# A change to a kernel

A Trainium2 kernel in raw Bass for eight cores. Each change is traced through the code before it is run; then its result is given, and at the end why.

## The inputs

The reference program's inputs, by name, type and shape, before any split over the cores:

~~~text
L0_attn_x: float32 [8, 256, 256]
L0_attn_wq: float32 [256, 2048]
L0_attn_wk: float32 [256, 2048]
L0_attn_wv: float32 [256, 2048]
L0_attn_conv_q: float32 [4, 2048]
L0_attn_conv_k: float32 [4, 2048]
L0_attn_conv_v: float32 [4, 2048]
L0_attn_wfa: float32 [256, 128]
L0_attn_wfb: float32 [128, 16]
L0_attn_wb: float32 [256, 16]
L0_attn_wga: float32 [256, 128]
L0_attn_wgb: float32 [128, 2048]
L0_attn_a_log: float32 [16]
L0_attn_dt_bias: float32 [16]
L0_attn_o_norm_w: float32 [128]
L0_attn_wo: float32 [2048, 256]
L0_attn_ln1_w: float32 [256]
L0_attn_ln2_w: float32 [256]
L0_attn_w_gate: float32 [256, 1024]
L0_attn_w_up: float32 [256, 1024]
L0_attn_w_down: float32 [1024, 256]
L0_ffn_router_w: float32 [256, 8]
L0_ffn_Wa: float32 [8, 256, 128]
L0_ffn_Wb: float32 [8, 128, 256]
~~~

## The kernel

This version passes the check below. Parts that the changes do not touch are left out, as marked.

~~~python
from contextlib import ExitStack
import concourse.bass as bass
from concourse import mybir
F32 = mybir.dt.float32
F32R = mybir.dt.float32r
U32 = mybir.dt.uint32
ALU = mybir.AluOpType
ACT = mybir.ActivationFunctionType
AX = mybir.AxisListType
LOG_EXP = "natural_log_exp_and_others"
SILU = "silu_and_others"
CORES = 8
P = 128
T, D = 256, 256
KT = D // P
TT_ = T // P
# ... lines 17 to 23 left out
PER = 2
UNITS = H // PER
CH = PER * TT_
N = CH * P
WSLOTS = 4
OSLOTS = 2
# ... lines 30 to 43 left out
YSLOTS = 4
# ... lines 45 to 47 left out
def wait(eng, sem, value):
    if value > 0:
        eng.wait_ge(sem, value)
# ... lines 51 to 71 left out
    def wait(self, eng):
        eng.wait_ge(self.sem, self.count)
# ... lines 74 to 87 left out
def allocate(nc, ctx):
# ... lines 89 to 147 left out
    g.ident = sb("ident", [P, P])
    g.ident_r = sb("ident_r", [P, P], F32R)
    g.upto = sb("upto", [P, P])
    g.after = sb("after", [P, P])
# ... lines 152 to 156 left out
    g.onorm = sb("onorm", [P, 1])
# ... lines 158 to 160 left out
    g.gT = room[:].rearrange("p (u n) -> p u n", u=UNITS)
    g.router = sb("router", [P, KT, NE])
    room = sb("projections_or_mlp", [P, WSLOTS * 3 * KT * PER * DH])
# ... lines 164 to 167 left out
    g.wgb = sb("wgb", [LOW, WSLOTS, PER * DH])
    g.wo = sb("wo", [P, OSLOTS, PER, D])
# ... lines 170 to 201 left out
    g.Kd = sb("Kd", [P, UNITS, PER, DH])
# ... lines 203 to 207 left out
    g.Y = [sb(f"Y{i}", [P, CH, P]) for i in range(YSLOTS)]
    g.flat = [sb(f"flat{i}", [P, SUBS, SUB]) for i in range(YSLOTS)]
# ... lines 210 to 214 left out
    g.St = sb("St", [P, PER, DH])
    g.QS = sb("QS", [P, CH, DH])
    g.O = by_chunk(g.conv[2][:])
    g.OG = g.xnT[:].rearrange("p k t -> p (k t)")
    g.og_parts = [rounded("og_hi", "experts_or_gates", 0, [P, UNITS, N]), rounded("og_lo", "Pt", 0, [P, UNITS, N])]
    g.wo_hi = rounded("wo_hi", "qT", 0, [P, UNITS, PER, D])
    g.wo_lo = rounded("wo_lo", "wo", 0, [P, OSLOTS, PER, D])
# ... lines 222 to 238 left out
    g.bank = [ctx.enter_context(nc.psum_tensor(f"bank{i}", [P, N], F32)) for i in range(8)]
# ... lines 240 to 272 left out
def norm_vector(nc, dve, g, S, n, x):
    stats_vector(nc, dve, g, S, n, x, "f", g.f_stats, g.f_mv)
    dve.wait_ge(S("rstd"), n + 1)
    for t in range(TT_):
        nc.vector.tensor_scalar(g.xn[:, t, :], x[:, t, :], g.f_mv[:, t, 0:1], g.rstd[:, t:t + 1], ALU.subtract,
                                ALU.mult).then_inc(S("xn"), 1)
    nc.vector.tensor_tensor(g.q1[:], g.f_mv[:, :, 1], g.rstd[:], ALU.mult).then_inc(*g.v.next())
    g.v.wait(dve)
    nc.vector.tensor_tensor(g.q2[:], g.q1[:], g.rstd[:], ALU.mult).then_inc(*g.v.next())
    g.v.wait(dve)
    nc.vector.tensor_scalar(g.q3[:], g.q2[:], float(D), 1e-24, ALU.mult, ALU.max).then_inc(S("q3"), 1)
def router_vector(nc, dve, g, S, n):
# ... lines 285 to 293 left out
    nc.vector.tensor_tensor(g.diff[:], g.logits[:], g.top[:, :, 0:1].to_broadcast([P, TT_, NE]), ALU.subtract
# ... lines 295 to 300 left out
    nc.vector.tensor_tensor(g.diff2[:], g.diff[:], spread(g.rn[:, :], [P, TT_, NE]), ALU.mult
# ... lines 302 to 314 left out
    nc.vector.tensor_tensor(g.chosen[:], g.ex[:], g.hits[:], ALU.mult).then_inc(*g.v.next())
# ... lines 316 to 320 left out
    nc.vector.scalar_tensor_tensor(out=g.comb[:], in0=g.chosen[:], scalar=0.5,
                                   in1=spread(g.rtotal[:, :], [P, TT_, NE]), op0=ALU.mult, op1=ALU.mult
                                   ).then_inc(*g.v.next())
    g.v.wait(dve)
def weigh(nc, dve, g, S, n, e, x, out):
    dve.wait_ge(S("down"), n * NE + e + 1)
    for t in range(TT_):
        if e > 0:
            dve.wait_ge(S("weighed"), (n * NE + e - 1) * TT_ + t + 1)
        nc.vector.scalar_tensor_tensor(
            out=out[:, t, :], in0=down_bank(g, n, e)[:, t * D:(t + 1) * D], scalar=g.comb[:, t, e:e + 1],
            in1=(x if e == 0 else out)[:, t, :], op0=ALU.mult, op1=ALU.add).then_inc(S("weighed"), 1)
# ... lines 333 to 341 left out
def second_vector(nc, dve, g, S):
    norm_vector(nc, dve, g, S, 1, g.x2)
    dve.wait_ge(S("xn_hi"), 2)
    nc.vector.tensor_tensor(g.xn_parts[1], g.bank[0][:].rearrange("p (k t) -> p k t", k=KT),
                            g.xn_parts[0].bitcast(F32), ALU.subtract).then_inc(S("xn_lo"), 1)
# ... lines 347 to 369 left out
def first_scalar(nc, act, g, S):
    def hidden(p):
        act.wait_ge(S("up"), p + 1)
        nc.scalar.activation(g.first_hidden[p], g.bank[2 + p % 2][:], ACT.Copy).then_inc(S("hc"), 1)
    norm_scalar(nc, act, g, S, 0)
    act.wait_ge(S("xT"), 1)
    nc.scalar.activation(g.xnT[:, 0, :], g.bank[XT_BANKS[0]][:, 0:T], ACT.Copy).then_inc(S("xn_hi"), 1)
# ... lines 377 to 381 left out
def second_scalar(nc, act, g, S):
    norm_scalar(nc, act, g, S, 1)
    act.wait_ge(S("xT"), KT + 1)
    nc.scalar.activation(g.xn_parts[0].rearrange("p k t -> p (k t)"), g.bank[0][:], ACT.Copy).then_inc(S("xn_hi"), 1)
    length_scalar(nc, act, g, S, 1)
    def hidden(p):
        act.wait_ge(S("up"), PAIRS + p + 1)
        wait(act, S("hc_lo"), p - 1)
        nc.scalar.activation(g.hc[p % 2][:], g.bank[2 + p % 2][:], ACT.Copy)
        nc.scalar.activation(g.hidden[p][0], g.bank[2 + p % 2][:], ACT.Copy).then_inc(S("hc"), 1)
# ... lines 392 to 402 left out
def first_tensor(nc, pe, g, S):
    for k in range(KT):
        for t in range(TT_):
            pe.wait_ge(S("xn"), t + 1)
            last = nc.tensor.transpose(g.bank[XT_BANKS[k]][:, t * P:(t + 1) * P], g.xn[:, t, k * P:(k + 1) * P],
                                       g.ident[:])
        last.then_inc(S("xT"), 1)
    warm(nc, g, 2)
# ... lines 411 to 440 left out
def second_tensor(nc, pe, g, S):
    pe.wait_ge(S("xn"), 2 * TT_)
    for k in range(KT):
        for t in range(TT_):
            last = nc.tensor.transpose(g.bank[0][:, k * T + t * P:k * T + (t + 1) * P], g.xn[:, t, k * P:(k + 1) * P],
                                       g.ident[:])
    last.then_inc(S("xT"), 1)
    warm(nc, g, 7)
# ... lines 449 to 479 left out
def second_pool(nc, pool, g, S):
    for p in range(PAIRS):
        for second in range(2):
# ... lines 483 to 486 left out
            nc.gpsimd.tensor_tensor(parts[1], w, parts[0].bitcast(F32), ALU.subtract).then_inc(S("experts_split"), 1)
    for p in range(PAIRS):
        pool.wait_ge(S("hc"), PAIRS + p + 1)
        nc.gpsimd.tensor_tensor(g.hidden[p][1], g.hc[p % 2][:], g.hidden[p][0].bitcast(F32), ALU.subtract
                                ).then_inc(S("hc_lo"), 1)
def gates_vector(nc, dve, g, S):
# ... lines 493 to 502 left out
    for t in range(TT_):
        nc.vector.tensor_scalar(g.xn[:, t, :], g.x1[:, t, :], g.a_mv[:, t, 0:1], g.both[:, t:t + 1],
                                ALU.subtract, ALU.mult).then_inc(S("hid"), 1)
    dve.wait_ge(S("rstd2"), 1)
    for t in range(TT_):
        nc.vector.tensor_scalar(g.res[:, t, :], g.x1[:, t, :], g.a_mv[:, t, 0:1], g.rstd2[:, t:t + 1],
                                ALU.subtract, ALU.mult)
# ... lines 510 to 515 left out
    nc.vector.tensor_scalar(g.zb[:], g.bank[4][:, TT_ * H:2 * TT_ * H].rearrange("p (t h) -> p t h", t=TT_), -1.0, 80.0,
                            ALU.mult, ALU.min).then_inc(S("zb"), 1)
# ... lines 518 to 522 left out
    nc.vector.scalar_tensor_tensor(out=g.decay[:].rearrange("p h t -> p t h"), in0=g.softplus[:], scalar=-1.0,
                                   in1=spread(g.ea[:, :], [P, TT_, H], 1), op0=ALU.mult, op1=ALU.mult
                                   ).then_inc(S("g"), 1)
def beta_vector(nc, dve, g, S):
# ... lines 527 to 531 left out
    nc.vector.tensor_scalar(g.neg_eg[:], g.eg[:], -1.0, None, ALU.mult)
def gates_scalar(nc, act, g, S):
# ... lines 534 to 543 left out
    for k in range(KT):
        last = nc.scalar.activation(g.hT[:, k, :], g.bank[0][:, k * T:(k + 1) * T], ACT.Copy, scale=g.ln1[:, k:k + 1])
    last.then_inc(S("hT"), 1)
    act.wait_ge(S("low"), 1)
    nc.scalar.activation(g.fa[:], g.bank[6][:, 0:T], ACT.Copy).then_inc(S("fa"), 1)
# ... lines 549 to 557 left out
def warm(nc, g, products, bank=7):
    for _ in range(products):
        nc.tensor.matmul(g.bank[bank][:, 0:P], g.ident[:], g.ident[:], start=True, stop=True)
def taps_tensor(nc, pe, g, S):
    pe.wait_ge(S("conv_in"), 48)
    for c in range(3):
        last = nc.tensor.transpose(g.bank[7][:, c * TAPS * H:(c + 1) * TAPS * H], g.conv_rows[:, c, :],
                                   g.ident[0:TAPS * H, 0:TAPS * H])
    last.then_inc(S("conv_T"), 1)
def gates_tensor(nc, pe, g, S):
    pe.wait_ge(S("taps_T"), 1)
    warm(nc, g, 18)
    for k in range(KT):
        for t in range(TT_):
            pe.wait_ge(S("hid"), t + 1)
            last = nc.tensor.transpose(g.bank[0][:, k * T + t * P:k * T + (t + 1) * P], g.xn[:, t, k * P:(k + 1) * P],
                                       g.ident[:])
    last.then_inc(S("hidT"), 1)
    warm(nc, g, 4)
    pe.wait_ge(S("hT"), 1)
    pe.wait_ge(S("small_in"), SMALL_LOADS * 16)
    for w, bank in ((g.wfa, 6), (g.wga, 5)):
        for k in range(KT):
            last = nc.tensor.matmul(g.bank[bank][:, 0:T], w[:, k, :], g.hT[:, k, :], start=(k == 0), stop=(k == KT - 1))
    last.then_inc(S("low"), 1)
def gate_products(nc, pe, g, S):
    for t in range(TT_):
        for k in range(KT):
            nc.tensor.matmul(g.bank[4][:, (TT_ + t) * H:(TT_ + t + 1) * H], g.hT[:, k, t * P:(t + 1) * P],
                             g.wbeta[:, k, :], start=(k == 0), stop=(k == KT - 1))
    pe.wait_ge(S("fa"), 1)
    for t in range(TT_):
        last = nc.tensor.matmul(g.bank[4][:, t * H:(t + 1) * H], g.fa[:, t * P:(t + 1) * P], g.wfb[:], start=True,
                                stop=True)
    last.then_inc(S("gates"), 1)
def decay_sums(nc, pe, g, S):
    pe.wait_ge(S("g"), 1)
    nc.tensor.matmul(g.bank[4][:, P:P + H * TT_], g.upto[:], g.decay[:].rearrange("p h t -> p (h t)"), start=True,
                     stop=True).then_inc(S("sums"), 1)
def decay_matrix(nc, pe, g, S, u):
    if u == 0:
        pe.wait_ge(S("gateT"), 1)
        pe.wait_ge(S("taps_T"), 1)
    pe.wait_ge(S("gm"), u + 1)
    wait(pe, S("Pt"), u - 1)
    bank = g.bank[6 + u % 2]
    nc.tensor.matmul(bank[:], g.after[:], g.gm[u % GM], start=True, stop=False)
    nc.tensor.matmul(bank[:], g.ident_r[:], spread(g.far_r[:, :], [P, CH, P], 1), start=False, stop=True
                     ).then_inc(S("D"), 1)
# ... lines 607 to 616 stand in the diff
    for c in range(CH):
        for q in (0, 2):
            last = nc.tensor.matmul(g.bank[1][sub(q + 1), c * SUB:(c + 1) * SUB], g.Lt[sub(q), a, c, sub(q + 1)],
                                    g.TT[sub(q), c, sub(0)], start=True, stop=True,
                                    tile_position=(q * SUB, (q + 1) * SUB))
    last.then_inc(S("F"), 1)
def turn_values(nc, pe, g, S, a):
    wait(pe, S("Vn"), a)
    for j in range(CH):
        last = nc.tensor.transpose(g.bank[0][:, j * P:(j + 1) * P], g.vT[:, a, j * P:(j + 1) * P], g.ident[:])
    last.then_inc(S("VT"), 1)
def finish_pairs(nc, pe, g, S, a):
    Y, bM = g.Y[a % YSLOTS], g.bank[1]
    pe.wait_ge(S(f"y_in{a % YSLOTS}"), (a // YSLOTS + 1) * 16 * SUBS)
    pe.wait_ge(S("F1"), a + 1)
    for c in range(CH):
        for q in (0, 2):
            nc.tensor.matmul(bM[sub(q), c * SUB:(c + 1) * SUB], g.F1[sub(q + 1), c, :], Y[sub(q + 1), c, sub(q + 1)],
                             start=True, stop=True, tile_position=((q + 1) * SUB, q * SUB))
        last = nc.tensor.matmul(bM[sub(1), (CH + c) * SUB:(CH + c + 1) * SUB], Y[sub(1), c, sub(1)],
                                g.F1[sub(1), c, :], start=True, stop=True, tile_position=(SUB, SUB))
    last.then_inc(S("X"), 1)
def merge_halves(nc, pe, g, S, a):
    pe.wait_ge(S("merged"), a + 1)
    for c in range(CH):
        last = nc.tensor.matmul(g.bank[1][LOW_HALF, c * 2 * SUB:(c + 1) * 2 * SUB], g.Lt[UP, a, c, LOW_HALF],
                                g.TT[UP, c, :], start=True, stop=True, tile_position=(0, 2 * SUB))
    last.then_inc(S("F'"), 1)
def finish_halves(nc, pe, g, S, a):
    pe.wait_ge(S("F2"), a + 1)
    for c in range(CH):
        last = nc.tensor.matmul(g.bank[1][UP, c * 2 * SUB:(c + 1) * 2 * SUB], g.F2[LOW_HALF, c, :],
                                g.Y[a % YSLOTS][LOW_HALF, c, LOW_HALF], start=True, stop=True,
                                tile_position=(2 * SUB, 0))
    last.then_inc(S("X'"), 1)
def copy_inverses(nc, act, g, S, u):
# ... lines 653 to 659 stand in the diff
    act.wait_ge(S("F"), a + 1)
    for q in (1, 3):
        last = nc.scalar.activation(g.F1[sub(q)], g.bank[1][sub(q), 0:CH * SUB].rearrange("p (c i) -> p c i", c=CH),
                                    ACT.Copy)
    last.then_inc(S("F1"), 1)
def copy_merged(nc, act, g, S, a):
    act.wait_ge(S("X"), a + 1)
    nc.scalar.activation(g.TT[sub(1), :, sub(0)],
                         g.bank[1][sub(1), CH * SUB:2 * CH * SUB].rearrange("p (c i) -> p c i", c=CH),
                         ACT.Copy, scale=-1.0)
    for q in (2, 0):
        last = nc.scalar.activation(g.Y[a % YSLOTS][sub(q), :, sub(q + 1)],
                                    g.bank[1][sub(q), 0:CH * SUB].rearrange("p (c i) -> p c i", c=CH), ACT.Copy,
                                    scale=-1.0)
        if q == 2:
            last.then_inc(S("merged"), 1)
def copy_lower_half(nc, act, g, S, a):
    act.wait_ge(S("F'"), a + 1)
    nc.scalar.activation(g.F2[LOW_HALF], g.bank[1][LOW_HALF, 0:CH * 2 * SUB].rearrange("p (c i) -> p c i", c=CH),
                         ACT.Copy).then_inc(S("F2"), 1)
def copy_halves(nc, act, g, S, a):
    act.wait_ge(S("X'"), a + 1)
    nc.scalar.activation(g.Y[a % YSLOTS][UP, :, LOW_HALF],
                         g.bank[1][UP, 0:CH * 2 * SUB].rearrange("p (c i) -> p c i", c=CH), ACT.Copy, scale=-1.0
                         ).then_inc(S("Y"), 1)
def cols(u):
    return slice(u * CH, (u + 1) * CH)
VECTOR_TAPS = (3, 3, 2)
def taps_done(u, c, steps=None):
    return u * sum(VECTOR_TAPS) + sum(VECTOR_TAPS[:c]) + (VECTOR_TAPS[c] if steps is None else steps)
def front_vector(nc, dve, g, S):
    def tap(u, c, step):
        s = step + TAPS - VECTOR_TAPS[c]
        if step == 0:
            dve.wait_ge(S("tap"), 3 * u + c + 1)
        else:
            dve.wait_ge(S("taps"), taps_done(u, c, step))
        for hh in range(PER):
            at = hh * T
            out = g.conv[c][:, at + s:at + T]
            last = nc.vector.scalar_tensor_tensor(
                out=out, in0=g.bank[c][:, at:at + T - s],
                scalar=g.taps[:, c * TAPS + TAPS - 1 - s, u * PER + hh:u * PER + hh + 1], in1=out, op0=ALU.mult,
# ... lines 703 to 710 left out
    def norm_beta(u):
        g.v.wait(dve)
        nc.vector.tensor_tensor(g.cs[:, cols(u)], g.rk[:, cols(u)],
                                g.beta[:].rearrange("p h t -> p (h t)")[:, cols(u)], ALU.mult).then_inc(*g.v.next())
    def lower(u):
# ... lines 716 to 718 left out
        for j in range(CH):
            last = nc.vector.scalar_tensor_tensor(
                out=g.Lt[:, u, j, :], in0=g.bank[5][:, j * P:(j + 1) * P], scalar=g.cs[:, u * CH + j:u * CH + j + 1],
                in1=g.Pt[:, u, j, :], op0=ALU.mult, op1=ALU.mult)
        last.then_inc(S("Lt"), 1)
    def scores(u):
        dve.wait_ge(S("KQ"), u + 1)
        dve.wait_ge(S("Kd"), u + 1)
        dve.wait_ge(S("Lt"), u + 1)
        nc.vector.tensor_tensor(g.Pt[:, u], by_chunk(g.bank[6][:]), g.Pt[:, u], ALU.mult).then_inc(S("QK"), 1)
# ... lines 729 to 757 left out
def front_scalar(nc, act, g, S):
    def tap(u, c):
        act.wait_ge(S("qkv"), 3 * u + c + 1)
        wait(act, S("qkv_silu"), 3 * (u - 1) + c + 1)
        for s, room in ((0, g.conv[c]), (1, g.second))[:TAPS - VECTOR_TAPS[c]]:
# ... lines 763 to 765 left out
            for hh in range(PER):
                at = hh * T
                last = nc.scalar.activation(room[:, at + s:at + T], g.bank[c][:, at:at + T - s], ACT.Copy,
                                            scale=g.taps[:, c * TAPS + TAPS - 1 - s, u * PER + hh:u * PER + hh + 1])
# ... lines 770 to 782 left out
    def keys(u):
        act.wait_ge(S("Pt"), u + 1)
        for i in range(PER):
            j = i * TT_
            last = nc.scalar.activation(g.Kd[:, u, i, :], g.bank[3][:, j * P:(j + 1) * P], ACT.Copy,
                                        scale=g.Pt[:, u, j, P - 1:P])
        last.then_inc(S("Kd"), 1)
# ... lines 790 to 792 left out
    def square_room(u):
        return by_chunk(g.gT[:, u, :]) if u < UNITS - 1 else by_chunk(g.conv[2][:])
    def gate(u):
        act.wait_ge(S("gate"), u + 1)
        wait(act, S("q2s"), u + (u < UNITS - 1))
        nc.scalar.activation(g.gT[:, u, :], g.bank[7][:], ACT.Silu).then_inc(S("gT"), 1)
# ... lines 799 to 838 left out
def front_tensor(nc, pe, g, S):
    def project(u, c):
        pe.wait_ge(S(f"unit_in{u % WSLOTS}"), (u // WSLOTS + 1) * 64)
        wait(pe, S("taps"), taps_done(u - 1, c))
        for hh in range(PER):
            for k in range(KT):
                last = nc.tensor.matmul(g.bank[c][:, hh * T:(hh + 1) * T],
                                        g.wqkv[:, u % WSLOTS, c, k, hh * DH:(hh + 1) * DH], g.hT[:, k, :],
                                        start=(k == 0), stop=(k == KT - 1))
        last.then_inc(S("qkv"), 1)
    def turn(u, bank, x, name):
        for j in range(CH):
            last = nc.tensor.transpose(bank[:, j * P:(j + 1) * P], x[:, u, j * P:(j + 1) * P], g.ident[:])
# ... lines 852 to 857 left out
    def gate(u):
        wait(pe, S("gT"), u)
        for hh in range(PER):
            last = nc.tensor.matmul(g.bank[7][:, hh * T:(hh + 1) * T], g.wgb[:, u % WSLOTS, hh * DH:(hh + 1) * DH],
                                    g.gateT[:], start=True, stop=True)
        last.then_inc(S("gate"), 1)
    project(0, 0)
    gate_products(nc, pe, g, S)
    project(0, 1)
    decay_sums(nc, pe, g, S)
    project(0, 2)
    for u in range(UNITS):
        decay_matrix(nc, pe, g, S, u)
    for r in range(1, UNITS + 1):
        front, u = r < UNITS, r - 1
        if front:
            project(r, 0)
        if r == 1:
            project(r, 1)
        pe.wait_ge(S("qkv_silu"), 3 * u + 2)
        wait(pe, S("k2"), u)
        wait(pe, S("Kd"), u)
# ... lines 880 to 882 left out
        if not front:
            gate(u)
            pe.wait_ge(S("taps"), taps_done(UNITS - 1, 1))
            turn_inverses(nc, pe, g, S, 0)
        if front and r > 1:
            project(r, 1)
# ... lines 889 to 898 left out
        if not front:
            turn_values(nc, pe, g, S, 0)
            finish_pairs(nc, pe, g, S, 0)
        if front:
            project(r, 2)
        if front:
            gate(u)
    pe.wait_ge(S("taps"), taps_done(UNITS - 1, 2))
    warm(nc, g, 4, 2)
    merge_halves(nc, pe, g, S, 0)
    warm(nc, g, 2, 2)
    finish_halves(nc, pe, g, S, 0)
    warm(nc, g, 2, 2)
def lb_slot(z):
    return z % 3
def vector_steps(z):
    return 2 * sum(SHARE[:z + 1])
def pool_steps(z):
    return 2 * sum(SUB - 1 - x for x in SHARE[:z + 1])
def invert(eng, ops, own, outer, g, S, z, j):
    Lb, Y = g.Lb[lb_slot(z)], g.Yb[:, z]
    if j == 0:
        eng.wait_ge(S(f"lb_in{lb_slot(z)}"), (z // 3 + 1) * 16 * SETS)
    elif j == SHARE[z]:
        eng.wait_ge(S("vector_inv"), vector_steps(z))
    width = j // SETS + 1
    shape = [P, width, SUB - 1 - j]
    terms = outer[:, 0:shape[1] * shape[2]].rearrange("b (x i) -> b x i", x=width)
    wait(eng, own.sem, own.count)
    ops.tensor_tensor(terms, spread(Lb[:, j, j + 1:], shape, 1), spread(Y[:, 0:width, j], shape), ALU.mult
                      ).then_inc(*own.next())
    own.wait(eng)
    ops.tensor_tensor(Y[:, 0:width, j + 1:], Y[:, 0:width, j + 1:], terms, ALU.subtract).then_inc(*own.next())
SPLIT_UNITS = UNITS - 2
def back_vector(nc, dve, g, S):
    turns = [(z, j) for z in range(BATCHES) for j in range(SHARE[z])]
    steps = Steps(S("vector_inv"))
    def some_steps(r, part):
        if r < len(ROUND_STEPS):
# ... lines 938 to 944 stand in the diff
            j = hh * TT_ + t
            last = nc.vector.scalar_tensor_tensor(
                out=g.res[:, t, :], in0=g.bank[6 + hh][:, t * D:(t + 1) * D],
                scalar=g.fo[:, p * CH + j:p * CH + j + 1], in1=g.res[:, t, :], op0=ALU.mult, op1=ALU.add)
            if t == TT_ - 1 or (p, hh) == (UNITS - 1, PER - 1):
                last.then_inc(S("added"), 1)
    for r in range(UNITS + 3):
        a, b, o, p = r, r - 1, r - 2, r - 3
        if 0 <= b < UNITS:
            dve.wait_ge(S("W0"), b + 1)
            wait(dve, S("Om"), b - 1)
# ... lines 956 to 972 stand in the diff
            dve.wait_ge(S("nk"), 1)
            wait(dve, S("W1"), a - 1)
# ... lines 975 to 980 stand in the diff
                last = nc.vector.scalar_tensor_tensor(
                    out=g.Vn[b % 2][:, j, :], in0=g.bank[3][:, j * DH:(j + 1) * DH],
# ... lines 983 to 989 stand in the diff
            dve.wait_ge(S("W1"), b + 1)
            nc.vector.tensor_tensor(half(g.U[b % 2], 1), half(by_chunk(g.bank[2][:]), 1),
                                    spread(g.cs[:, cols(b)].rearrange("p (b c) -> p b c", c=TT_)[:, :, 1],
                                           [P, PER, DH]), ALU.mult).then_inc(S("U1"), 1)
        if 0 <= o < UNITS:
            dve.wait_ge(S("so"), o + 1)
# ... lines 996 to 1010 stand in the diff
            dve.wait_ge(S("QSo"), b + 1)
            wait(dve, S("OT"), b)
            wait(dve, S("so"), b)
            nc.vector.tensor_tensor(g.O, by_chunk(g.bank[4][:]), g.QS[:], ALU.add).then_inc(S("O"), 1)
        some_steps(r, 3)
def key_lengths(nc, act, g, S):
    nc.scalar.preload_act_table_set(LOG_EXP)
    act.wait_ge(S("ssq"), UNITS)
    nc.scalar.activation(g.lnk[:], g.ssq[:], ACT.Ln).then_inc(*g.a.next())
    g.a.wait(act)
    nc.scalar.activation(g.nk[:], g.lnk[:], ACT.Exp, scale=0.5).then_inc(S("nk"), 1)
def back_scalar(nc, act, g, S):
    for r in range(1, UNITS + 2):
        a, b, o = r, r - 1, r - 2
        if a < UNITS:
            copy_pairs(nc, act, g, S, a)
        if a < UNITS:
            copy_merged(nc, act, g, S, a)
        if 0 <= b < UNITS:
            act.wait_ge(S("S"), b + 1)
            nc.scalar.activation(g.St[:], half(by_chunk(g.bank[2][:]), 1), ACT.Copy).then_inc(S("St"), 1)
        if a < UNITS:
            copy_lower_half(nc, act, g, S, a)
        if 0 <= o < SPLIT_UNITS:
            act.wait_ge(S("OG"), o + 1)
            nc.scalar.activation(g.og_parts[0][:, o, :], g.bank[5][:], ACT.Copy).then_inc(S("split_high"), 1)
        if 0 <= o < UNITS:
            act.wait_ge(S("O"), o + 1)
            for j in range(CH):
                last = nc.scalar.activation(g.vT[:, o, j * P:(j + 1) * P], g.O[:, j, :], ACT.Square,
                                            accum_out=g.so[:, o * CH + j:o * CH + j + 1])
            last.then_inc(S("so"), 1)
        if 0 <= b < UNITS:
            act.wait_ge(S("QSm"), b + 1)
            wait(act, S("O"), b)
            act.wait_ge(S("QS_blank"), 1)
            for j in (1, 3):
                last = nc.scalar.activation(g.QS[:, j, :], g.bank[4][:, j * DH:(j + 1) * DH], ACT.Copy,
                                            scale=g.eg[:, b * CH + j:b * CH + j + 1])
# ... lines 1050 to 1058 stand in the diff
            act.wait_ge(S("eo"), o + 1)
            nc.scalar.activation(g.lno[:, cols(o)], g.eo[:, cols(o)], ACT.Ln).then_inc(*g.a.next())
            g.a.wait(act)
# ... lines 1062 to 1068 stand in the diff
        if o == 0:
            pe.wait_ge(S("gT"), UNITS)
# ... lines 1071 to 1077 stand in the diff
                last = three_products(nc, out, lambda part, k: g.og_parts[part][:, o, j * P:(j + 1) * P],
                                      lambda part, k: (g.wo_hi[:, o], g.wo_lo[:, o % OSLOTS])[part][:, hh, :], 1)
# ... lines 1080 to 1091 stand in the diff
            pe.wait_ge(S("Vn"), b + 1)
            wait(pe, S("U1"), b)
            for j in (0, 2):
# ... lines 1095 to 1102 stand in the diff
            for j in range(CH):
                last = nc.tensor.transpose(g.bank[5][:, j * P:(j + 1) * P], g.O[:, j, :], g.ident[:])
# ... lines 1105 to 1128 stand in the diff
                    last = nc.tensor.matmul(bank[:, j * DH:(j + 1) * DH], x[:, b, j * P:(j + 1) * P], g.St[:, i, :],
                                            start=True, stop=True)
# ... lines 1131 to 1147 stand in the diff
        if carry:
            pe.wait_ge(S("U1"), b + 1)
            pe.wait_ge(S("QSo"), b + 1)
            if b == 0:
                pe.wait_ge(S("QK"), UNITS)
            for j in range(CH):
                last = nc.tensor.matmul(bO[:, j * DH:(j + 1) * DH], g.Pt[:, b, j, :], U[:, j, :], start=True, stop=True)
# ... lines 1155 to 1162 stand in the diff
        last = nc.vector.tensor_scalar(g.xn[:, t, :], g.res[:, t, :], g.rms2[:, t:t + 1], None, ALU.mult)
    last.then_inc(S("h2"), 1)
    nc.vector.tensor_tensor(g.x2[:], g.x1[:], g.res[:], ALU.add).then_inc(S("x12"), 1)
    for k in range(KT):
        dve.wait_ge(S("h2T"), k + 1)
        nc.vector.scalar_tensor_tensor(out=g.h_parts[1][:, k, :], in0=g.bank[(0, 6)[k]][:, 0:T],
                                       scalar=g.ln2[:, k:k + 1], in1=g.h_parts[0][:, k, :].bitcast(F32), op0=ALU.mult, op1=ALU.subtract
                                       ).then_inc(S("h2_lo"), 1)
    for p in range(NM // 2):
        dve.wait_ge(S("silu"), p + 1)
        dve.wait_ge(S("mup"), p + 1)
        nc.vector.tensor_tensor(g.act_m[p % 2][:], g.bank[3 + p % 2][:], g.act_g[p % 2][:], ALU.mult
                                ).then_inc(S("act_m"), 1)
        dve.wait_ge(S("act_hi"), p + 1)
        wait(dve, S("mdown"), p - 1)
        nc.vector.tensor_tensor(g.act_lo[p % 2], g.act_m[p % 2][:], g.act_hi[p % 2].bitcast(F32), ALU.subtract
                                ).then_inc(S("act_lo"), 1)
    dve.wait_ge(S("mdown"), NM // 2)
    dve.wait_ge(S("x12"), 1)
    nc.vector.tensor_tensor(g.x2[:], g.x2[:], by_tile(g.bank[5]), ALU.add).then_inc(S("x2"), 1)
    dve.wait_ge(S("x2"), 1)
def mlp_scalar(nc, act, g, S):
    for t in range(TT_):
        act.wait_ge(S("added"), UNITS * PER + t)
        last = nc.scalar.activation(g.act_g[0][:, t * D:(t + 1) * D], g.res[:, t, :], ACT.Square,
                                    accum_out=g.ms[:, t:t + 1])
    last.then_inc(S("ms"), 1)
    act.wait_ge(S("ms"), 1)
    nc.scalar.activation(g.lnm[:], g.ms[:], ACT.Ln, scale=1.0 / D, bias=EPS).then_inc(*g.a.next())
    g.a.wait(act)
    nc.scalar.activation(g.rms2[:], g.lnm[:], ACT.Exp, scale=-0.5).then_inc(S("rms2"), 1)
    nc.scalar.preload_act_table_set(SILU)
    act.wait_ge(S("h2x"), 1)
    for k in range(KT):
        nc.scalar.activation(g.h_parts[0][:, k, :], g.bank[(0, 6)[k]][:, 0:T], ACT.Copy, scale=g.ln2[:, k:k + 1]
                             ).then_inc(S("h2T"), 1)
    for p in range(NM // 2 + 1):
        if p < NM // 2:
            act.wait_ge(S("mgate"), p + 1)
            wait(act, S("act_m"), p - 1)
            nc.scalar.activation(g.act_g[p % 2][:], g.bank[1 + p % 2][:], ACT.Silu).then_inc(S("silu"), 1)
        if p > 0:
            act.wait_ge(S("act_m"), p)
            wait(act, S("mdown"), p - 2)
            nc.scalar.activation(g.act_hi[(p - 1) % 2], g.act_m[(p - 1) % 2][:], ACT.Copy).then_inc(S("act_hi"), 1)
    nc.scalar.preload_act_table_set(LOG_EXP)
def mlp_tensor(nc, pe, g, S):
    pe.wait_ge(S("added"), UNITS * PER + TT_ - 1)
    warm(nc, g, 6)
    pe.wait_ge(S("h2"), 1)
    for k in range(KT):
        for t in range(TT_):
            last = nc.tensor.transpose(g.bank[(0, 6)[k]][:, t * P:(t + 1) * P], g.xn[:, t, k * P:(k + 1) * P], g.ident[:])
# ... lines 1216 to 1218 left out
        for w, bank, sem, used in ((g.gate_parts, 1, "mgate", "silu"), (g.up_parts, 3, "mup", "act_m")):
# ... lines 1220 to 1247 left out
    warm(nc, g, 15)
def split_mlp(nc, pool, g, S):
# ... lines 1250 to 1252 left out
    for w, parts, units in ((g.w_gate, g.gate_parts, 0), (g.w_up, g.up_parts, UNITS // 2),
# ... lines 1254 to 1256 left out
        for i in range(PIECES):
            nc.gpsimd.tensor_copy(piece(parts[0], i), piece(w, i)).then_inc(*g.p.next())
            g.p.wait(pool)
            last = nc.gpsimd.tensor_tensor(piece(parts[1], i), piece(w, i), piece(parts[0], i).bitcast(F32),
                                           ALU.subtract)
        last.then_inc(S("mlp_split"), 1)
SMALL_LOADS = 4 + 2 + 2 * KT + 1
def program(nc, d):
    with ExitStack() as ctx:
        S = Semaphores(nc, ctx)
# ... lines 1267 to 1271 left out
        def _(sp):
# ... lines 1273 to 1283 left out
            sp.dma_start(g.onorm[:], d["o_norm_w"].rearrange("(p a) -> p a", a=1)).then_inc(S("small_in"), 16)
            for c, src in enumerate((d["conv_q"], d["conv_k"], d["conv_v"])):
                sp.dma_start(g.conv_rows[:, c, :], src.rearrange("t (h p) -> (t h) p", p=P)).then_inc(S("conv_in"), 16)
            def load_front(u):
                n = slice(u * PER * DH, (u + 1) * PER * DH)
# ... lines 1289 to 1291 left out
            def load_gate(u):
                sp.dma_start(g.wgb[:, u % WSLOTS, :], d["wgb"][:, u * PER * DH:(u + 1) * PER * DH]
                             ).then_inc(S(f"unit_in{u % WSLOTS}"), 16)
            def load_out(u):
                sp.dma_start(g.wo[:, u % OSLOTS], d["wo"][u * PER * DH:(u + 1) * PER * DH, :].rearrange(
                    "(h p) n -> p h n", p=P)).then_inc(S(f"wo_in{u % OSLOTS}"), 16)
# ... lines 1298 to 1300 left out
            for u in range(OSLOTS):
                load_out(u)
            shape = "(z s i c r) x -> z s i c r x"
            size = dict(z=BATCHES, s=SUBS, i=BATCH, c=CH, r=SUB)
            Ld, Yd = (x.rearrange(shape, **size) for x in (d["l_dram"], d["y_dram"]))
            l_flat, y_flat = (x.rearrange("(z b r) x -> z b r x", z=BATCHES, r=SUB) for x in (d["l_dram"], d["y_dram"]))
            y_rows = d["y_dram"].rearrange("(z s i b) x -> z i s b x", z=BATCHES, s=SUBS, i=BATCH)
            def blocks_out(u):
                sp.wait_ge(S("Lt"), u + 1)
                for s in range(SUBS):
                    sp.dma_start(Ld[u // BATCH, s, u % BATCH].rearrange("c r x -> r c x"),
                                 g.Lt[s * SUB:(s + 1) * SUB, u, :, s * SUB:(s + 1) * SUB]
                                 ).then_inc(S(f"l_out{u // BATCH % 2}"), 16)
            def blocks_in(z):
                sp.wait_ge(S(f"l_out{z % 2}"), (z // 2 + 1) * 16 * SUBS * BATCH)
                if lb_slot(z) == FAR_BATCH:
                    sp.wait_ge(S("D"), UNITS)
                elif z > FAR_BATCH:
                    sp.wait_ge(S("inv"), pool_steps(lb_slot(z)))
                for k in range(SETS):
                    sp.dma_start(g.Lb[lb_slot(z)][k * BLOCKS:(k + 1) * BLOCKS], l_flat[z]
                                 ).then_inc(S(f"lb_in{lb_slot(z)}"), 16)
            def inverses_out(z):
                sp.wait_ge(S("inv"), pool_steps(z))
                for k in range(SETS):
                    sp.dma_start(y_flat[z].rearrange("b (m k) i -> k b m i", k=SETS)[k],
                                 g.Yb[k * BLOCKS:(k + 1) * BLOCKS, z]).then_inc(S(f"y_out{z % 2}"), 16)
            def inverses_in(u):
                sp.wait_ge(S(f"y_out{u // BATCH % 2}"), (u // BATCH // 2 + 1) * 16 * SETS)
                sp.wait_ge(S("blank"), 1)
                wait(sp, S("W1"), u - YSLOTS + 1)
                sp.dma_start(g.flat[u % YSLOTS][:], y_rows[u // BATCH, u % BATCH].rearrange("s b x -> b s x")
                             ).then_inc(S(f"flat_in{u % YSLOTS}"), 16)
                for s in range(SUBS):
                    sub = slice(s * SUB, (s + 1) * SUB)
                    sp.dma_start(g.Y[u % YSLOTS][sub, :, sub], Yd[u // BATCH, s, u % BATCH].rearrange("c r x -> r c x")
                                 ).then_inc(S(f"y_in{u % YSLOTS}"), 16)
            def load_next_front(u):
                sp.wait_ge(S("qkv"), 3 * (u - WSLOTS) + 3)
                load_front(u)
# ... lines 1341 to 1347 stand in the diff
                    load_next_front(u + WSLOTS)
                blocks_out(u)
                if u == 5:
                    inverses_out(0)
                if u % BATCH == BATCH - 1 and u < UNITS - 1:
                    blocks_in(u // BATCH)
                if u == 5:
                    inverses_in(0)
                    inverses_in(1)
            blocks_in(3)
            inverses_out(1)
            inverses_in(2)
            inverses_in(3)
# ... lines 1361 to 1377 stand in the diff
            for t in range(TT_):
                sp.wait_ge(S("weighed"), (2 * NE - 1) * TT_ + t + 1)
                sp.dma_start(out_rows[:, t], g.x1[:, t]).then_inc(S("out"), 16)
            sp.wait_ge(S("out"), 16 * TT_)
        @block.gpsimd
        def _(pool):
            nc.gpsimd.memset(g.ident[:], 0.0).then_inc(*g.p.next())
            nc.gpsimd.memset(g.upto[:], 1.0).then_inc(*g.p.next())
            nc.gpsimd.memset(g.mask[:, 0, :], 1.0).then_inc(*g.p.next())
            nc.gpsimd.memset(g.mask[:, 1, :], 0.0).then_inc(*g.p.next())
            g.p.wait(pool)
            nc.gpsimd.affine_select(out=g.ident[:], in_=g.ident[:], compare_op=ALU.not_equal, fill=1.0, base=0,
                                    pattern=[[-1, P]], channel_multiplier=1).then_inc(S("masks"), 1)
            nc.gpsimd.affine_select(out=g.upto[:], in_=g.upto[:], compare_op=ALU.is_ge, fill=0.0, base=0,
                                    pattern=[[1, P]], channel_multiplier=-1).then_inc(S("masks"), 1)
            nc.gpsimd.affine_select(out=g.mask[:, 0, :], in_=g.mask[:, 0, :], compare_op=ALU.is_ge, fill=0.0, base=-1,
                                    pattern=[[-1, P]], channel_multiplier=1).then_inc(S("masks"), 1)
            nc.gpsimd.affine_select(out=g.mask[:, 1, :], in_=g.mask[:, 1, :], compare_op=ALU.is_ge, fill=FAR, base=0,
                                    pattern=[[1, P]], channel_multiplier=-1).then_inc(S("masks"), 1)
            nc.gpsimd.iota(g.iota[:], pattern=[[1, NE]], base=0, channel_multiplier=0,
                           allow_small_or_imprecise_dtypes=True).then_inc(S("iota"), 1)
            nc.gpsimd.memset(g.Yb[:], 0.0).then_inc(*g.p.next())
            g.p.wait(pool)
            for k in range(SETS):
                part = g.Yb[k * BLOCKS:(k + 1) * BLOCKS]
                nc.gpsimd.affine_select(out=part, in_=part, compare_op=ALU.not_equal, fill=1.0, base=k,
                                        pattern=[[0, BATCHES], [SETS, WIDE], [-1, SUB]], channel_multiplier=0
                                        ).then_inc(*g.p.next())
            g.p.wait(pool)
            for x in [*g.Y, g.TT]:
                last = nc.gpsimd.memset(x[:], 0.0)
            last.then_inc(S("blank"), 1)
            nc.gpsimd.memset(g.QS[:], 0.0).then_inc(S("QS_blank"), 1)
            def masked_decays(u):
                wait(pool, S("D"), u - GM + 1)
                nc.gpsimd.tensor_tensor(g.gm[u % GM], spread(g.upto[:, :], [P, CH, P], 1),
                                        spread(g.decay[:].rearrange("p h t -> p (h t)")[:, cols(u)], [P, CH, P]),
                                        ALU.mult).then_inc(S("gm"), 1)
# ... lines 1416 to 1419 left out
            nc.gpsimd.memset(g.second[:].rearrange("p (h t) -> p h t", h=PER)[:, :, 0:1], 0.0
# ... lines 1421 to 1460 left out
        def _(pe):
            pe.wait_ge(S("masks"), 1)
            warm(nc, g, 10)
# ... lines 1464 to 1470 left out
def ffn_masks(nc, dve, g, S):
# ... lines 1472 to 1474 left out
    nc.vector.tensor_copy(g.ident_r[:], g.ident[:]).then_inc(S("masks_r"), 1)
_INS = ['wq', 'wk', 'wv', 'conv_q', 'conv_k', 'conv_v', 'wfa', 'wfb', 'wb', 'wga', 'wgb', 'a_log', 'dt_bias',
        'o_norm_w', 'wo', 'ln1_w', 'ln2_w', 'w_gate', 'w_up', 'w_down']
# ... lines 1478 to 1499 left out
~~~

## The check

Each version is built for the chip and then run in the instruction-level simulator with its race detector on. The run must end, and the outputs must be finite and agree with the reference within bounds. A version can fail by a data race, a semaphore race, a deadlock, NaN or inf, wrong values, a read of memory that it has not written, or a refusal by the build. The simulator fills memory that was never written with NaN and refuses most reads of bytes that still belong to an earlier tile.

## Change 1, to the kernel above

~~~diff
--- before.py
+++ after.py
@@ -607,10 +607,12 @@
 def sub(q):
     return slice(q * SUB, (q + 1) * SUB)
 UP, LOW_HALF = slice(0, 2 * SUB), slice(2 * SUB, P)
+def turned_bank(g, u):
+    return g.bank[3 if u else 1]
 def turn_inverses(nc, pe, g, S, u):
     pe.wait_ge(S(f"flat_in{u % YSLOTS}"), (u // YSLOTS + 1) * 16)
-    wait(pe, S("Y"), u)
-    nc.tensor.transpose(g.bank[1][:, 0:P], g.flat[u % YSLOTS][:].rearrange("p s x -> p (s x)"), g.ident[:]
+    wait(pe, S("R1"), u - 1)
+    nc.tensor.transpose(turned_bank(g, u)[:, 0:P], g.flat[u % YSLOTS][:].rearrange("p s x -> p (s x)"), g.ident[:]
                         ).then_inc(S("YT"), 1)
 def merge_pairs(nc, pe, g, S, a):
     pe.wait_ge(S("TT"), a + 1)
@@ -653,7 +655,7 @@
     act.wait_ge(S("YT"), u + 1)
     wait(act, S("F'"), u)
     act.wait_ge(S("blank"), 1)
-    turned = g.bank[1][:, 0:P].rearrange("p (c i) -> p c i", c=CH)
+    turned = turned_bank(g, u)[:, 0:P].rearrange("p (c i) -> p c i", c=CH)
     nc.scalar.activation(g.TT[sub(1), :, sub(1)], turned[sub(1)], ACT.Copy)
     nc.scalar.activation(g.TT[:, :, sub(0)], turned, ACT.Copy).then_inc(S("TT"), 1)
 def copy_pairs(nc, act, g, S, a):
@@ -938,7 +940,7 @@
             for _ in range(min(ROUND_STEPS[r][part], len(turns))):
                 invert(dve, nc.vector, steps, g.outer[1], g, S, *turns.pop(0))
     def add_projected(p, hh):
-        dve.wait_ge(S("proj"), p + 1 + (hh if p == UNITS - 1 else 0))
+        dve.wait_ge(S("proj"), p * PER + hh + 1)
         dve.wait_ge(S("fo"), p + 1)
         wait(dve, S("added"), p * PER + hh)
         for t in range(TT_):
@@ -956,17 +958,8 @@
             nc.vector.tensor_tensor(half(g.U[b % 2], 0), half(by_chunk(g.bank[2][:]), 0),
                                     spread(g.cs[:, cols(b)].rearrange("p (b c) -> p b c", c=TT_)[:, :, 0],
                                            [P, PER, DH]), ALU.mult).then_inc(S("U0"), 1)
-        if 0 <= p < UNITS:
+        if p >= UNITS - 2:
             add_projected(p, 0)
-            if o != UNITS - 1:
-                add_projected(p, 1)
-        if 0 <= o < UNITS:
-            dve.wait_ge(S("OT"), o + 1)
-            dve.wait_ge(S("gT"), o + 1)
-            wait(dve, S("proj"), o)
-            nc.vector.scalar_tensor_tensor(out=g.bank[5][:] if o < SPLIT_UNITS else g.OG, in0=g.bank[5][:],
-                                           scalar=g.onorm[:, 0:1], in1=g.gT[:, o, :], op0=ALU.mult, op1=ALU.mult
-                                           ).then_inc(S("OG"), 1)
         some_steps(r, 0)
         if a < UNITS:
             dve.wait_ge(S("VT"), a + 1)
@@ -975,6 +968,16 @@
             nc.vector.tensor_tensor(g.Vn[a % 2], by_chunk(g.bank[0][:]),
                                     spread(g.nk[:, cols(a)], [P, CH, DH]), ALU.mult).then_inc(S("Vn"), 1)
         some_steps(r, 1)
+        if 0 <= o < UNITS:
+            dve.wait_ge(S("OT"), o + 1)
+            dve.wait_ge(S("gT"), o + 1)
+            if o == UNITS - 1:
+                dve.wait_ge(S("proj"), o * PER)
+            nc.vector.scalar_tensor_tensor(out=g.bank[5][:] if o < SPLIT_UNITS else g.OG, in0=g.bank[5][:],
+                                           scalar=g.onorm[:, 0:1], in1=g.gT[:, o, :], op0=ALU.mult, op1=ALU.mult
+                                           ).then_inc(S("OG"), 1)
+        if 0 <= p < UNITS - 2:
+            add_projected(p, 0)
         if 0 <= b < UNITS:
             dve.wait_ge(S("KS"), b + 1)
             for j in (1, 3):
@@ -983,7 +986,7 @@
                     scalar=g.neg_eg[:, b * CH + j:b * CH + j + 1], in1=g.Vn[b % 2][:, j, :], op0=ALU.mult, op1=ALU.add)
             last.then_inc(S("R1"), 1)
         if 0 <= o < SPLIT_UNITS:
-            dve.wait_ge(S("split_high"), 2 * o + 2)
+            dve.wait_ge(S("split_high"), 2 * o + 1)
             nc.vector.tensor_tensor(g.og_parts[1][:, o, :], g.bank[5][:], g.og_parts[0][:, o, :].bitcast(F32), ALU.subtract
                                     ).then_inc(S("split_low"), 1)
         if 0 <= b < UNITS:
@@ -996,15 +999,15 @@
             dve.wait_ge(S("cq"), 1)
             nc.vector.scalar_tensor_tensor(out=g.eo[:, cols(o)], in0=g.so[:, cols(o)], scalar=1.0 / DH,
                                            in1=g.cq[:, cols(o)], op0=ALU.mult, op1=ALU.add).then_inc(S("eo"), 1)
-        if o == UNITS - 1:
+        if 0 <= p < UNITS:
             add_projected(p, 1)
         if r == 0:
             dve.wait_ge(S("q2s"), UNITS)
             nc.vector.tensor_scalar(g.cq[:], g.q2sum[:], EPS, float(DH) * EPS, ALU.add, ALU.mult).then_inc(S("cq"), 1)
         some_steps(r, 2)
-        if 0 <= b < SPLIT_UNITS:
-            dve.wait_ge(S("split_high"), 2 * b + 1)
-            nc.vector.tensor_tensor(g.wo_lo[:, b % OSLOTS], g.wo[:, b % OSLOTS], g.wo_hi[:, b].bitcast(F32), ALU.subtract
+        if 0 <= o < SPLIT_UNITS:
+            dve.wait_ge(S("split_high"), 2 * o + 2)
+            nc.vector.tensor_tensor(g.wo_lo[:, o % OSLOTS], g.wo[:, o % OSLOTS], g.wo_hi[:, o].bitcast(F32), ALU.subtract
                                     ).then_inc(S("split_low"), 1)
         if 0 <= b < UNITS:
             dve.wait_ge(S("Om"), b + 1)
@@ -1050,9 +1053,9 @@
             last.then_inc(S("QSo"), 1)
         if a < UNITS:
             copy_halves(nc, act, g, S, a)
-        if 0 <= b < SPLIT_UNITS:
-            act.wait_ge(S(f"wo_in{b % OSLOTS}"), (b // OSLOTS + 1) * 16)
-            nc.scalar.activation(g.wo_hi[:, b], g.wo[:, b % OSLOTS], ACT.Copy).then_inc(S("split_high"), 1)
+        if 0 <= o < SPLIT_UNITS:
+            act.wait_ge(S(f"wo_in{o % OSLOTS}"), (o // OSLOTS + 1) * 16)
+            nc.scalar.activation(g.wo_hi[:, o], g.wo[:, o % OSLOTS], ACT.Copy).then_inc(S("split_high"), 1)
         if a + 1 < UNITS:
             copy_inverses(nc, act, g, S, a + 1)
         if 0 <= o < UNITS:
@@ -1062,7 +1065,7 @@
             nc.scalar.activation(g.fo[:, cols(o)], g.lno[:, cols(o)], ACT.Exp, scale=-0.5).then_inc(S("fo"), 1)
 def back_tensor(nc, pe, g, S):
     bW, bS, bO = g.bank[2], g.bank[3], g.bank[4]
-    def project(o, hh):
+    def project(o, hh, tiles=range(TT_)):
         pe.wait_ge(S(f"wo_in{o % OSLOTS}"), (o // OSLOTS + 1) * 16)
         pe.wait_ge(S("OG"), o + 1)
         wait(pe, S("added"), (o - 1) * PER + hh + 1 if o else 0)
@@ -1071,7 +1074,7 @@
             pe.wait_ge(S("QK"), UNITS)
         if o < SPLIT_UNITS:
             pe.wait_ge(S("split_low"), 2 * o + 2)
-        for t in range(TT_):
+        for t in tiles:
             j = hh * TT_ + t
             out = g.bank[6 + hh][:, t * D:(t + 1) * D]
             if o < SPLIT_UNITS:
@@ -1080,12 +1083,16 @@
             else:
                 last = nc.tensor.matmul(out, g.OG[:, j * P:(j + 1) * P], g.wo[:, o % OSLOTS, hh, :], start=True,
                                         stop=True)
-        if hh == PER - 1 or o == UNITS - 1:
+        if t == TT_ - 1:
             last.then_inc(S("proj"), 1)
-    turn_inverses(nc, pe, g, S, 1)
+    def turn_next(a):
+        turn_values(nc, pe, g, S, a)
+        turn_inverses(nc, pe, g, S, a)
+    pe.wait_ge(S("Kd"), UNITS)
+    turn_next(1)
     for r in range(1, UNITS + 2):
-        a, b, o = r, r - 1, r - 2
-        merge, carry, read = a < UNITS, 0 <= b < UNITS, 0 <= o < UNITS
+        a, b, o, p = r, r - 1, r - 2, r - 3
+        merge, carry, read, write = a < UNITS, 0 <= b < UNITS, 0 <= o < UNITS, 0 <= p < UNITS - 2
         if carry:
             Yb, Vn, U = g.Y[b % YSLOTS], g.Vn[b % 2], g.U[b % 2]
             pe.wait_ge(S("Y"), b + 1)
@@ -1095,8 +1102,11 @@
                 last = nc.tensor.matmul(bW[:, j * DH:(j + 1) * DH], Yb[:, j, :], Vn[:, j, :], start=True, stop=True)
             last.then_inc(S("W0"), 1)
         if merge:
-            turn_values(nc, pe, g, S, a)
             merge_pairs(nc, pe, g, S, a)
+        if write:
+            project(p, 0)
+        elif merge:
+            warm(nc, g, 3)
         if read:
             pe.wait_ge(S("O"), o + 1)
             wait(pe, S("OG"), o)
@@ -1105,24 +1115,23 @@
             last.then_inc(S("OT"), 1)
         if merge:
             finish_pairs(nc, pe, g, S, a)
-        if r == 1:
-            warm(nc, g, 2)
         if carry:
             pe.wait_ge(S("U0"), b + 1)
             for i, j in enumerate((0, 2)):
                 last = nc.tensor.matmul(bW[:, (j + 1) * DH:(j + 2) * DH], g.Kd[:, b, i, :], U[:, j, :], start=True,
                                         stop=True)
             last.then_inc(S("S"), 1)
+        if write:
+            project(p, 1, [0])
+        elif merge:
+            warm(nc, g, 1)
         if merge:
             merge_halves(nc, pe, g, S, a)
-        if r == 1:
-            warm(nc, g, 1)
         if carry:
             pe.wait_ge(S("St"), b + 1)
             wait(pe, S("R1"), b)
             wait(pe, S("O"), b)
             if b == 0:
-                pe.wait_ge(S("Kd"), UNITS)
                 pe.wait_ge(S("q2s"), UNITS)
             for x, bank, sem in ((g.kT, bS, "KS"), (g.qT, bO, "QSm")):
                 for i, j in enumerate((1, 3)):
@@ -1131,17 +1140,20 @@
                 last.then_inc(S(sem), 1)
         if merge:
             finish_halves(nc, pe, g, S, a)
-        if r == UNITS:
-            project(o, 0)
         if carry:
             pe.wait_ge(S("R1"), b + 1)
             for j in (1, 3):
                 last = nc.tensor.matmul(bW[:, j * DH:(j + 1) * DH], Yb[:, j, :], Vn[:, j, :], start=True, stop=True)
             last.then_inc(S("W1"), 1)
+        if a + 1 < UNITS:
+            turn_next(a + 1)
+        if write:
+            project(p, 1, [1])
         if r == UNITS + 1:
             warm(nc, g, 4, 0)
-        if read and r != UNITS:
+        if o >= UNITS - 2:
             project(o, 0)
+        if o == UNITS - 1:
             project(o, 1)
         if r == 1:
             warm(nc, g, 1)
@@ -1155,8 +1167,6 @@
             last.then_inc(S("Om"), 1)
         if r == UNITS:
             project(o, 1)
-        if a + 1 < UNITS:
-            turn_inverses(nc, pe, g, S, a + 1)
 def mlp_vector(nc, dve, g, S):
     dve.wait_ge(S("rms2"), 1)
     for t in range(TT_):
@@ -1341,7 +1351,7 @@
                 sp.wait_ge(S("gate"), u - WSLOTS + 1)
                 load_gate(u)
             def load_next_out(u):
-                sp.wait_ge(S("proj"), u - OSLOTS + 1)
+                sp.wait_ge(S("proj"), (u - OSLOTS + 1) * PER)
                 load_out(u)
             for u in range(UNITS):
                 if u + WSLOTS < UNITS:
@@ -1361,17 +1371,16 @@
             sp.wait_ge(S("qkv"), 3 * UNITS)
             sp.dma_start(g.w_gate, d["w_gate"].rearrange("(k p) n -> p k n", p=P)).then_inc(S("mlp_in"), 16)
             sp.dma_start(g.w_up, d["w_up"].rearrange("(k p) n -> p k n", p=P)).then_inc(S("mlp_in"), 16)
-            load_next_out(2)
             inverses_out(2)
             inverses_in(4)
             inverses_in(5)
+            load_next_out(2)
             sp.dma_start(g.w_down, d["w_down"].rearrange("(m p) n -> p m n", p=P)).then_inc(S("mlp_in"), 16)
             load_next_out(3)
             inverses_out(3)
-            load_next_out(4)
             inverses_in(6)
             inverses_in(7)
-            for u in range(5, UNITS):
+            for u in range(4, UNITS):
                 load_next_out(u)
             sp.wait_ge(S("OG"), UNITS)
             ffn_load(sp, g, S, d)
~~~

### Trace

1. Hunks in order.
 - `turned_bank`: bank 1 for u = 0, bank 3 otherwise; `turn_inverses` waits R1 instead of Y, and `copy_inverses` reads the same bank.
 - `add_projected` counts proj as `p * PER + hh + 1`.
 - `back_vector`: the OG product (bank 5) moves after Vn; `add_projected(p, 0)` moves there for p < UNITS - 2; `add_projected(p, 1)` moves after eo; split_high/split_low order changes; the wo split goes from b to o.
 - `back_scalar`: the wo_hi copy goes from b to o.
 - `back_tensor`: `project` gets `tiles` and moves one round later for p < UNITS - 2; `turn_next` joins VT (bank 0) and YT (bank 3) before Om; Kd wait moves forward; warms on bank 7.
 - SP: `load_next_out` waits `(u - OSLOTS + 1) * PER`; loads 2 and 4 move.
 The last `inverses_in(7)` gives UNITS = 8, and `SPLIT_UNITS` = 6.

2. Bank 3, matmul writes against readers. KS writes columns 1 and 3, R1 reads them on VectorE, and the transpose writes columns 0:P. The Trainium skill's PSUM page makes any two engines on one bank and quadrant a collision, so disjoint columns do not help. `turn_inverses(a + 1)` waits R1 >= a; in round r = a, b + 1 = a, so this round's R1 has finished. ScalarE then reads bank 3 after YT and raises TT. The next KS comes after `merge_pairs`, which has `pe.wait_ge(S("TT"), a + 1)`. For u = 7 in round 6, R1 >= 6, then TT >= 8 before the KS of round 7. Closed.

3. First use of bank 3, u = 1. `wait(pe, S("R1"), 0)` waits for nothing. The earlier reader `keys` is covered by `pe.wait_ge(S("Kd"), UNITS)`. Could squares of the keys (k2) still read bank 3? `turn_values(1)` waits Vn >= 1, which needs nk, which needs `S("ssq")` at UNITS. The k2 lines are left out, but nk is computed from the finished sums, so the same wait stands in front.

4. Bank 1 lost the Y wait. `merge_pairs(a)` writes bank 1 while `copy_halves(a - 1)` may read it? The carry block of the same round has `pe.wait_ge(S("Y"), b + 1)`, with b + 1 = a, before `merge_pairs(a)`. Closed. TT reuse keeps `wait(act, S("F'"), u)`.

5. Bank 0. `turn_values(a + 1)` waits Vn >= a + 1, raised by VectorE earlier in round a. VectorE needs VT a + 1 for that, from the previous round's `turn_next`. In these rounds vT[a + 1] is overwritten only by the Square of that unit, rounds later. Closed.

6. Bank 5. With projection delayed, may OT(o) overwrite a product still being split? In round r = o + 2, `project(p, 0)` with p = o - 1 precedes OT and waits split_low >= 2p + 2 = 2o. Round 3: split_low >= 2. Round 8: p = 5, split_low >= 12. Round 9 has no write, but o = 6 reads bank 5 into g.OG, and OT(7) waits OG >= 7. Closed.

7. Split counts. ScalarE in one round raises the og copy first, then wo: 2o + 1, then 2o + 2. VectorE waits exactly these and raises split_low in the same order. For o = 0 they are 1 and 2; for o = 5, 11 and 12. wo_hi[o] shares qT and is now written a round later, after QSm(o). Closed.

8. proj counts. `if t == TT_ - 1` raises nothing for tiles [0] and one for [1]. Round 3 gives 1, 2; round 8 gives 11, 12, then project(6, 0) and (6, 1) give 13, 14; round 9 gives 15, 16. OG(7) overwrites g.OG after proj >= 14, when both halves of unit 6 are read. Closed.

9. Banks 6 and 7. project(p, 1, [0]) waits added 2p, so VectorE has left bank 7; VectorE reads it again only after proj 2p + 2. Warms on bank 7 run only where `write` is false and `merge` true, rounds 1 and 2. Is the last gate still in bank 7 at the first warm? W0 waits Vn 1, behind nk, which comes after the Silu work if ScalarE keeps the table order; that order is left out. Project keeps its own gT wait.

10. wo slots and SP order. load(2) waits proj 2 (round 3) and is needed in round 4 by ScalarE; load(3) waits proj 4 (round 4), needed in round 5; load(4) waits proj 6 (round 5), needed in round 6; load(7) waits proj 12, available in round 8 before project(6, 0), needed in round 9. inverses_in(6) stands behind load(3), whose proj 4 comes at the end of round 4; turn_inverses(6) needs it in round 5. inverses_in(5) needs W1 >= 2 and is used in round 4. No cycle.

11. VectorE against TensorE within round r. add(p, 0) before R1 needs project(p, 0), which needs only last round's OG and split_low. R1 needs KS, which needs St and R1 b. add(p, 1) comes after U1 and needs project(p, 1, [1]), after W1 and `turn_next`. In round 8, project(6, 0) needs added 11 and project(6, 1) needs added 12, both reached. In round 9 add(6, 0) and (6, 1) free project(7, 0) and (7, 1). Closed.

12. Inverse steps. `turn_next` now stands before Om and before project(p, 1, [1]). If VectorE had inversion steps for that batch in part 2 or 3 of the same round, it would wait at add(p, 1) or O while TensorE waits on flat_in. Batch 2 is needed in round 3 and batch 3 in round 5. `ROUND_STEPS` is left out, so this stays open; steps finished in the early rounds would make it harmless.

13. The first `turn_next(1)` waits Vn 1, hence nk from ScalarE's `key_lengths`. `copy_inverses(1)` on ScalarE needs YT 2 behind that. If `key_lengths` were called after `copy_inverses(1)`, this would be a cycle. The call site is left out, so this is open too.

14. End counts. `added` reaches 15 after add(7, 0) and 17 after the two increments of add(7, 1), matching `UNITS * PER + t` and `UNITS * PER + TT_ - 1`. Operands are unchanged in kind: fp32 transposes into PSUM, with at most one PSUM tensor input per VectorE instruction.

15. Weighing. All printed data and count orders close. The riskiest new access is the transpose into bank 3, closed by the R1 wait and the TT wait in `merge_pairs`. The remaining risk is deadlock through the unprinted `ROUND_STEPS` or the place of `key_lengths`; nothing printed shows either cycle. The forecast is a pass.

Verdict before the run: it passes the check (chance of passing: 71 in 100).

### Result

The version passed the check. It also gave the right result on a Trainium2 chip.

## Why change 1 passed

A near version deadlocked:

~~~text
DeadlockException: Deadlock detected!
simulate(): machine quiescent with 17 timeline(s) still parked — deadlock:
  core 0 I-1609: parked on SemWait { wait: SyncWait { sync_type: semaphore, id: 139, ant_name: Some("proj"), wait_mode: sem_ge_imm, wait_value: Some(6), wait_reg: None }, receive_overhead_ns: 11 }
  core 0 I-2433: parked on SemWait { wait: SyncWait { sync_type: semaphore, id: 241, ant_name: Some("YT"), wait_mode: sem_ge_imm, wait_value: Some(7), wait_reg: None }, receive_overhead_ns: 4 }
  core 0 I-282: parked on SemWait { wait: SyncWait { sync_type: semaphore, id: 139, ant_name: Some("proj"), wait_mode: sem_ge_imm, wait_value: Some(6), wait_reg: None }, receive_overhead_ns: 0 }
[cut]
~~~

From that version to this one:

~~~diff
--- before.py
+++ after.py
@@ -1379,8 +1379,7 @@
             load_next_out(3)
             inverses_out(3)
-            load_next_out(4)
             inverses_in(6)
             inverses_in(7)
-            for u in range(5, UNITS):
+            for u in range(4, UNITS):
                 load_next_out(u)
             sp.wait_ge(S("OG"), UNITS)
~~~

The easiest break is the order of loads on the SP queue. `load_next_out(4)` waits `(u - OSLOTS + 1) * PER` = 3 * 2 = 6 on proj. The count reaches 2 in round 3, 4 in round 4 and 6 in round 5, at `project(p, 1, [1])` with p = 2. In that round `turn_next(a + 1)`, with a = 5, comes first on the tensor queue, and `turn_inverses` waits for the `flat_in` load made by `inverses_in(6)`.

The near version put `load_next_out(4)` ahead of `inverses_in(6)`. SP waited for proj 6, the tensor queue waited for SP, and proj 6 stood behind that wait. The message fits: YT at 7 is `act.wait_ge(S("YT"), u + 1)` in `copy_inverses` for u = 6. The two waits on proj 6 are likely the load of SP and `add_projected(2, 1)`, whose value is 2 * 2 + 1 + 1 = 6; the message does not name the engines.

Here `inverses_in(6)` follows `load_next_out(3)`, which needs only proj 4, raised at the end of round 4. Load 4 comes after `inverses_in(7)`, through `for u in range(4, UNITS):`, and ScalarE first needs it in round 6, for o = 4. The rule is from the code: a wait holds every later load on its queue.

The trace in hindsight. The forecast was right. Step 10 decided it: it recounted the loads against the rounds and found `inverses_in(6)` behind proj 4 only. It did not try load 4 ahead of that load. Step 11 is false in "needs only last round's OG and split_low": `project` also waits for `wo_in` and, for p = 1 and up, for `added` at (p - 1) * 2 + 1 before hh = 0. `wo_in` is the semaphore that ties it to SP. Steps 12 and 13 rested on left-out lines, `ROUND_STEPS` and the call of `key_lengths`; the pass settles that neither made a deadlock. Step 9 also left the table order open, and the pass shows no race there in the simulator.

To carry over. When a load that waits for a later stage's count shares a queue with loads that feed an earlier stage, find the round that raises the count and check that no load needed before that point stands behind the wait.
